# Predicated copy into the payload tile of PSUM during the VectorE set-up, just before the per-chunk pipeline starts

A Trainium2 kernel in raw Bass, reviewed for correctness before it was run.

## The reference

~~~python
import numpy as np
import jax
import jax.numpy as jnp
def _softmax(x, axis=-1):
    return jax.nn.softmax(x, axis=axis)
def _gelu(x):
    return jax.nn.gelu(x, approximate=True)
def _silu(x):
    return jax.nn.silu(x)
def _sigmoid(x):
    return jax.nn.sigmoid(x)
def _layernorm(x, axis=-1, eps=1e-05):
    m = jnp.mean(x, axis=axis, keepdims=True)
    v = jnp.var(x, axis=axis, keepdims=True)
    return (x - m) / jnp.sqrt(v + eps)
def _scatter_add(tgt, idx, src, axis=0):
    return tgt.at[idx].add(src)
def _segment_sum(src, seg, n):
    return jax.ops.segment_sum(src, seg, n)
kernel_name = 'mk_gnn_resnorm_d2_gnn_r8_fd6dff'
def setup_inputs(seed: int=0):
    np.random.seed(seed)
    _w = jnp.asarray
    def _rec_inputs():
        import jax
        import jax.numpy as jnp
        _gk = jax.random.key(seed)
        x = -0.0009044 + 1 * jax.random.normal(jax.random.fold_in(_gk, 1), (12500, 16), jnp.float32)
        src = jax.random.randint(jax.random.fold_in(_gk, 2), (400000,), 0, 12500, jnp.int32)
        dst = jax.random.randint(jax.random.fold_in(_gk, 3), (400000,), 0, 12500, jnp.int32)
        _o = jnp.argsort(dst, stable=True)
        src = src[_o]
        dst = dst[_o]
        edge_attr_16 = 0.000189758 + 1.00013 * jax.random.normal(jax.random.fold_in(_gk, 11), (400000, 16), jnp.float32)
        edge_attr_2 = jax.random.uniform(jax.random.fold_in(_gk, 12), (400000, 2), jnp.float32, 0.0, 1)
        return (x, src, dst, edge_attr_16, edge_attr_2)
    x, src, dst, edge_attr_16, edge_attr_2 = _rec_inputs()
    def _L0_gnn_setup():
        import jax, jax.numpy as jnp
        import numpy as np
        N_NODES = 12500
        N_EDGES = 400000
        N_CH = 16
        DT_MIN, DT_MAX = (0.01, 2.0)
        EPS = 1e-06
        key = jax.random.key(seed)
        k1, k2, k3 = jax.random.split(key, 3)
        u = jax.random.normal(k1, (N_NODES, N_CH), dtype=jnp.float32)
        edge_index = jax.random.randint(k2, (2, N_EDGES), 0, N_NODES, dtype=jnp.int64)
        edge_attr = jax.random.uniform(k3, (N_EDGES, 2), dtype=jnp.float32)
        dt = jnp.full((1,), 0.2, dtype=jnp.float32)
        g = jnp.full((1,), 9.81, dtype=jnp.float32)
        return {'u': u, 'edge_index': edge_index, 'edge_attr': edge_attr, 'dt': dt, 'g': g}
    _L0_gnn_all = _L0_gnn_setup()
    _L0_gnn_in = {k: v for k, v in _L0_gnn_all.items() if k in ('dt', 'g')}
    del _L0_gnn_all
    def _L1_gnn_setup():
        import jax, jax.numpy as jnp
        import numpy as np
        N_NODES = 12500
        N_EDGES = 400000
        D_FEAT = 16
        key = jax.random.key(seed)
        k1, k2, k3 = jax.random.split(key, 3)
        x = jax.random.normal(k1, (N_NODES, D_FEAT), dtype=jnp.float32)
        edge_index = jax.random.randint(k2, (2, N_EDGES), 0, N_NODES, dtype=jnp.int64)
        edge_attr = jax.random.normal(k3, (N_EDGES, D_FEAT), dtype=jnp.float32)
        return {'x': x, 'edge_index': edge_index, 'edge_attr': edge_attr}
    _L1_gnn_all = _L1_gnn_setup()
    _L1_gnn_in = {k: v for k, v in _L1_gnn_all.items() if k in ()}
    del _L1_gnn_all
    return {'x': x, 'src': src, 'dst': dst, 'edge_attr_16': edge_attr_16, 'edge_attr_2': edge_attr_2, 'L0_gnn_dt': _L0_gnn_in['dt'], 'L0_gnn_g': _L0_gnn_in['g']}
def reference(x, src, dst, edge_attr_16, edge_attr_2, L0_gnn_dt, L0_gnn_g):
    import jax
    import jax.numpy as jnp
    def _L0_gnn_ref(u, edge_index, edge_attr, dt, g):
        import jax, jax.numpy as jnp
        import numpy as np
        N_NODES = 12500
        N_EDGES = 400000
        N_CH = 16
        DT_MIN, DT_MAX = (0.01, 2.0)
        EPS = 1e-06
        src, dst = (edge_index[0], edge_index[1])
        N = u.shape[0]
        dx = jnp.maximum(edge_attr[:, 0], EPS)
        inv_dx = 1.0 / dx
        slope_e = edge_attr[:, 1] * inv_dx
        diff = (u[dst] - u[src]) * inv_dx[:, None]
        d1 = jax.ops.segment_sum(diff, dst, num_segments=N) - jax.ops.segment_sum(diff, src, num_segments=N)
        slope_edge = jnp.broadcast_to(slope_e[:, None], (slope_e.shape[0], u.shape[1]))
        S = jax.ops.segment_sum(slope_edge, dst, num_segments=N)
        dt_c = jnp.clip(dt, DT_MIN, DT_MAX)
        u_next = u - dt_c * (u * d1 + g * S)
        return u_next
    def _L1_gnn_ref(x, edge_index, edge_attr):
        import jax, jax.numpy as jnp
        import numpy as np
        N_NODES = 12500
        N_EDGES = 400000
        D_FEAT = 16
        nb_node = x.shape[0]
        dst = edge_index[1]
        sums = jax.ops.segment_sum(edge_attr, dst, num_segments=nb_node)
        counts = jax.ops.segment_sum(jnp.ones((edge_attr.shape[0],), dtype=edge_attr.dtype), dst, num_segments=nb_node)
        denom = jnp.where(counts > 0, counts, jnp.ones_like(counts))
        return sums / denom[:, None]
    edge_index = jnp.stack([src, dst])
    x = _layernorm(x + _L0_gnn_ref(x, edge_index, edge_attr_2, L0_gnn_dt, L0_gnn_g), axis=-1)
    x = _layernorm(x + _L1_gnn_ref(x, edge_index, edge_attr_16), axis=-1)
    return x
_drawn_inputs = setup_inputs
def setup_inputs(seed=0):
    import zlib
    import numpy as np
    out = dict(_drawn_inputs(seed))
    spreads = {}
    factors = {}
    for name, (base, spread) in spreads.items():
        noise = np.random.default_rng([zlib.crc32(name.encode()), seed]).standard_normal(out[name].shape)
        drawn = base * np.exp(spread * noise) if base else spread * noise
        out[name] = jnp.asarray(drawn.astype(out[name].dtype))
    for name, factor in factors.items():
        out[name] = (out[name] * factor).astype(out[name].dtype)
    return out
~~~

## The kernel before

This version passed the check below.

Parts that the change does not touch are left out, as marked.

~~~python
import concourse.bass as bass
from concourse import mybir
from contextlib import ExitStack
def gnn_kernel(nc, x, src, dst, edge_attr_16, edge_attr_2, dt_in, g_in, out):
    f32, bf16, f16, i32 = mybir.dt.float32, mybir.dt.bfloat16, mybir.dt.float16, mybir.dt.int32
    ALU = mybir.AluOpType
    ACT = mybir.ActivationFunctionType
    AX = mybir.AxisListType.X
    ds = bass.ds
    P = 128
    NODES, F = x.shape
    EDGES = src.shape[0]
    J = 25
    CH = P * J
    C = EDGES // CH
    assert C * CH == EDGES and C % 2 == 1 and C <= P and C >= 7
    LO = P // F
    HI = -(-NODES // LO)
    HB = -(-HI // 32) * 8
    HCOL = 4 * HB
    LASTB = HI - 3 * HB
    HOT = 3 * HB + -(-LASTB // 4) * 4
    assert 0 < LASTB <= HB and HOT <= HCOL
    WIN = 112
    PWIN = 64
    JA = 13
    PARTS = [(0, JA), (JA, J)]
    SPL = 3
    HLV = 2
    V = 2 * F + 2
    ONE = V - 1
    PADN = NODES + 140
    XR = 125
    XC = NODES // XR
    HT = -(-HI // P)
    FULLH = NODES // LO // P
    SIXTEENS = XR // 16 * 16
    RING, LEAD = 13, 12
    assert XR == C
    assert NODES <= 1 << 14 and WIN == 16 * 7 and PWIN == 1 << 6
    FAR = 1 << 15
    EPS = 1e-5
    xparts_d = nc.dram_tensor("xparts_d", [PADN, SPL * F], bf16, kind="Internal").ap()
    rel_d = nc.dram_tensor("rel_d", [C, CH], f16, kind="Internal").ap()
# ... lines 45 to 49 left out
    with ctx:
        def sb(name, shape, dt):
            return ctx.enter_context(nc.sbuf_tensor(name, shape, dt))
        def pb(name, shape, dt):
            return ctx.enter_context(nc.psum_tensor(name, shape, dt))
        def sem(name):
            return ctx.enter_context(nc.semaphore(name))
# ... lines 57 to 71 left out
        dst_rel2 = sb("dst_rel2", [P, J, 2], f16)
        lo_i = sb("lo_i", [P, J], i32)
        hi_i = sb("hi_i", [P, J], i32)
        hi_f = sb("hi_f", [P, 2, J], f32)
        lo_hot = sb("lo_hot", [P, J, LO], f16)
        SPREAD = J * HLV * LO * F
# ... lines 78 to 84 left out
        PARTW = SPL * V
# ... lines 86 to 120 left out
        QS = 8
        stage_tab = sb("stage_tab", [1, (C + 1) * QS], i32)
        gdt = sb("gdt", [P, 4], f32)
        ps_src = pb("ps_src", [P, 4, 512], f32)
        ps_x = pb("ps_x", [P, 3, 512], f32)
        ps_w = pb("ps_w", [P, 512], f32)
        PER = 10
        PAY0 = P // 2
        assert PAY0 + J * (F + 1) <= 512
        pay = ps_w[:, PAY0:PAY0 + J * (F + 1)].rearrange("p (j v) -> p j v", v=F + 1)
        x_dst = pay[:, :, 0:F]
        scaled = ps_x[:, 1, 0:J * F].rearrange("p (j f) -> p j f", f=F)
        left = ps_x[:, 2, 0:J * (F + 1)].rearrange("p (j v) -> p j v", v=F + 1)
        TPB = 512 * 4 // (P * 2)
        turned = ps_x[:, :, :].rearrange("p q n -> p (q n)").bitcast(bf16).rearrange("p (j e) -> p j e", e=P)
        turned_last = ps_w[:, 0:P // 2].bitcast(bf16)
        further_node = fin_mem[:, :].bitcast(bf16)[:, 0:J * P].rearrange("p (j e) -> p j e", e=P)
        x_rows = dst_sum[0:XR, 0:XC * F]
        x_rest = dst_sum[0:XR, XC * F:2 * XC * F].rearrange("p (n f) -> p n f", f=F)
        CLEAR = (2 * XC * F, 2 * XC * F + CH)
# ... lines 141 to 220 left out
        PAIRS = (C - 3) // 2
        def bc(ap, axis, n):
            u = ap.unsqueeze(axis)
            shape = list(u.shape)
# ... lines 225 to 236 left out
        HALF = LO // 2
        turned_src = ps_src[:, :, :].rearrange("p q (h m) -> p (q h) m", m=P)
        def fin_bank(h, half):
            return [ps_x[:, 0, :], ps_x[:, 1, :], ps_x[:, 2, :], ps_w][h % 2 * 2 + half]
        big = fin_mem
        NF = HT * P
# ... lines 243 to 255 left out
        TURN_AT, PART_AT = 3, 7
        TAIL = NODES * F - FULLH * P * P
        TROW, TCOL = TAIL // P, TAIL % P
        SUM_AT, ROWS_AT = 11, 6
        BANK_AT = ROWS_AT + PER // 2
        FIVES = J // 5
        EARLY = 3
        LATE_AT = {2: 1, 3: 1, 8: 2}
        PIECES = {2: ["x_of_dst"], 3: ["x_in", "rel2"], 4: ["dst_hot"], 5: ["diff"], 6: ["attr_left", "dst_hot"], 7: ["pay", "lo"],
                  8: ["dst_hot"], 9: ["scale", "dst_hot"], 10: ["scaled", "attr_parts"], 11: ["left", "dst_hot"], 12: ["parts"], 14: ["dst_rel"],
                  15: ["spread"], 16: ["spread"], 18: ["spread"], 19: ["spread"], 22: ["spread"], 23: ["spread"], 24: ["slope"]}
        FIRST_PIECES = {0: ["dst_rel", "slope"]}
        SECOND_PIECES = {0: ["attr_left", "rel2"] + ["dst_hot"] * 5 + ["attr_parts", "dst_rel", "x_of_dst", "x_in", "lo", "diff", "pay", "scale", "scaled", "left", "parts",
                            "slope"] + ["spread"] * 6}
        FIRST_HALF = ["dst_rel", "slope"]
        A_STEPS, B_STEPS, W_STEPS = 2, 21, 3
        NSTEP = A_STEPS + B_STEPS + W_STEPS
        HOTS_FREE, HOTS_READY = 5, 2
# ... lines 274 to 363 left out
        def _(pool):
# ... lines 365 to 381 left out
            AHEAD, GROUP = 10, 5
# ... lines 383 to 389 left out
            nc.gpsimd.tensor_tensor(attr.rearrange("p h (l f) -> p (h l) f", f=F),
                                    sum_f.rearrange("p h l v -> p (h l) v")[:, :, F + 1:2 * F + 1],
                                    bc(stat[:, 2 * HT * LO:3 * HT * LO], 2, F), ALU.mult).then_inc(attr_ready, 1)
        @block.scalar
        def _(act):
# ... lines 395 to 426 left out
            def finish(n, k, b, first=False):
# ... lines 428 to 430 left out
                if isinstance(n, int) and n == 0:
                    act.wait_ge(lo_ready, 1)
                    nc.scalar.copy(lo_rows[:, :, :, :], bc(lo_hot[:, :, :], 3, F)).then_inc(lo_rows_ready, 1)
                act.wait_ge(pay_ready, n + 1)
                nc.scalar.copy(parts[:, :, 0, 0:F + 1], pay[:, :, :]).then_inc(part0_ready, 1)
                act.wait_ge(scaled_ready, n + 1)
                if not (isinstance(n, int) and n == 0):
# ... lines 438 to 441 left out
                if not (isinstance(n, int) and n == 0):
                    act.wait_ge(lo_ready, n + 1)
                    nc.scalar.copy(lo_rows[:, :, :, :], bc(lo_hot[:, :, :], 3, F)).then_inc(lo_rows_ready, 1)
            def attr_parts(m, k, b, first=False):
                act.wait_ge(a16_loaded[b], k * 32 + 32)
# ... lines 447 to 491 left out
        def _(pe):
# ... lines 493 to 496 left out
            for part in range(2):
                nc.tensor.matmul(ps_x[0:1, 0, part * P:part * P + C], part_lim[0:C, part:part + 1], ident[0:C, 0:C], start=True, stop=True)
            for t in range(3):
                last = nc.tensor.matmul(ps_x[:, 1, t * P:t * P + C], ones[0:C, :], base_diag[0:C, t, 0:C], start=True, stop=True)
            last.then_inc(tab_sum, 1)
            pe.wait_ge(gi_done, 3)
# ... lines 503 to 508 left out
            def take_row(nodes, window, j):
                return nc.tensor.matmul(ps_x[:, j // PER, (j % PER) * SPL * F:(j % PER + 1) * SPL * F],
                                        nodes[0:WIN, j, :], window, start=True, stop=True)
            def take_rows(nodes, window):
# ... lines 513 to 540 left out
                pe.wait_ge(dst_hot_ready, 1)
                pe.wait_ge(parts_ready, 1)
                for j in range(J):
                    last = take_sum(j)
                last.then_inc(win_sum_ready, 1)
                further_sums(further_span(pe, 0, sum_tab))
            def further_sums(span):
                def more(g, first):
                    pe.wait_ge(more_dhot, g + 1)
                    further_sum().then_inc(more_sum, 1)
                further_in(pe, span, more)
            def first_matmul(out_bank, weights, moving, stop):
                return nc.tensor.matmul(out_bank, weights, moving, start=False, stop=stop)
            def matmul_again(out_bank, weights, moving, stop):
                return nc.tensor.add_instruction(mybir.InstMatmult(
                    name=nc.get_next_instruction_name(), engine=pe.engine, start_tensor_calc=False, stop_tensor_calc=stop,
                    tile_size=(P, P), tile_position=(0, 0), ldweights=False,
                    ins=[pe.lower_ap(moving), pe.lower_ap(weights)], outs=[pe.lower_ap(out_bank)]))
            def tile(c, j, stop, does_sums, does_rows):
                if j % HOTS_READY == 0:
                    pe.wait_ge(hi_hot_ready, c * J + j + min(HOTS_READY, J - j))
                for k in range(HLV):
                    weights = spread[:, j, k, :, :].rearrange("p l f -> p (l f)")
                    for q in range(4):
                        wide = HB if q < 3 else LASTB
                        last = (matmul_again if q else first_matmul)(ps_src[:, q, 0:wide], weights, hi_hot[:, slot(j), q * HB:q * HB + wide],
                                                                     stop and k == HLV - 1)
                    if k == HLV - 1:
                        last.then_inc(hi_hot_free, 1)
                    first, count = (0, 1) if k == 0 else (1, 2)
                    for s in range((j - SUM_AT) * 3 + first, (j - SUM_AT) * 3 + first + count):
                        if does_sums and 0 <= s < J:
                            one = take_sum(s)
                            if s == J - 1:
                                one.then_inc(win_sum_ready, 1)
                    r = (j - ROWS_AT) * 2 + k
                    if does_rows and 0 <= r < J:
                        one = take_row(node_of_dst, xwin[0:WIN, :], r)
                        if r == J - 1:
                            one.then_inc(x_dst_ready, 1)
            def turn_sums(h):
                n = min(P, HCOL - h * P)
                if h == 0:
                    pe.wait_ge(win_added, C)
                if h >= 2:
                    pe.wait_ge(fin_free, h - 1)
                for l in range(LO):
                    last = nc.tensor.transpose(fin_bank(h, l // HALF)[0:n, (l % HALF) * SPL * V:(l % HALF + 1) * SPL * V],
                                               dst_sum[0:SPL * V, h * P * LO + l:h * P * LO + l + (n - 1) * LO + 1:LO],
                                               ident[0:SPL * V, 0:SPL * V])
                last.then_inc(fin_dst, 1)
            def stage(c, finish, begin):
                if finish:
                    further_rows(c + 1)
                    span = further_span(pe, c + 1, sum_tab)
                for j in range(J):
                    if j % 5 == 0:
                        pe.wait_ge(spread_ready, c * FIVES + (j // 5 + 1))
                    if j == SUM_AT and finish:
                        pe.wait_ge(dst_hot_ready, c + 2)
                        pe.wait_ge(parts_ready, c + 2)
                        pe.wait_ge(win_added, c + 1)
                    if j == ROWS_AT and begin:
                        pe.wait_ge(win_loaded, c * 16 + 48)
                        pe.wait_ge(node_hot_ready, c + 3)
                        pe.wait_ge(x_dst_added, c + 2)
                    if j == BANK_AT and begin:
                        pe.wait_ge(parts_ready, c + 2)
                    tile(c, j, not finish and j == J - 1, finish, begin)
                    if j == SUM_AT + (J - 1) // 3 and finish:
                        further_sums(span)
                    if not finish and 0 <= j - TURN_AT < HT:
                        turn_sums(j - TURN_AT)
            pe.wait_ge(tables_ready, 1)
            x_of_dst(0)
            further_rows(0)
            pe.wait_ge(x_dst_added, 1)
            pe.wait_ge(parts_ready, 1)
            x_of_dst(1)
            window_sums_first()
            with pe.Fori(0, C - 2) as i:
                stage(i, True, True)
            stage(C - 2, True, False)
            stage(C - 1, False, False)
            nc.tensor.matmul(ps_w[0:1, 0:1], ident[:, 0:1], ident[:, 0:1], start=True, stop=True).then_inc(src_done, 1)
            for h in range(HT):
                n = min(P, HCOL - h * P)
                q = (h * P + n - 1) // HB
                pe.wait_ge(src_in[0], q // 2 + 1)
                if q:
                    pe.wait_ge(src_in[1], (q + 1) // 2)
                nc.tensor.transpose(turned_src[0:n, h if h < H2 else h + 8 - H2, :], src_t[:, h * P:h * P + n], ident[:, :]).then_inc(fin_ps, 1)
        @block.vector
        def _(dve):
            v = nc.vector
            count = [0]
            def step(ins):
                count[0] += 1
                ins.then_inc(dve_step, 1)
            def settle(base=0):
                dve.wait_ge(dve_step, base + count[0])
            v.memset(zeros[:, :], 0.0).then_inc(zeros_ready, 1)
            step(v.memset(ones[:, :], 1.0))
            v.memset(top[:, :], 0.0).then_inc(hi_hot_free, LEAD)
            v.memset(x_fin[:, FULLH, :], 0.0).then_inc(x_fin_clear, 1)
            step(v.memset(lim[:, :], 0.0))
            step(v.memset(stage_tab[:, :], 0))
            v.memset(dx[:, :], 0.0).then_inc(more_x, 1)
            v.memset(w[:, :], 0.0).then_inc(more_a, 1)
            v.memset(more_rel[:, :], 0.0).then_inc(more_b, 1)
            step(v.memset(parts_mem[:, :], 0.0))
            dve.wait_ge(gi_done, 3)
            step(v.tensor_copy(col_f[:, :], col_i[:, :]))
            step(v.tensor_copy(row_f[:, :], row_i[:, :]))
            v.tensor_scalar(row_neg[:, :], row_i[:, :], -1.0, None, ALU.mult).then_inc(row_neg_ready, 1)
            settle()
            step(v.memset(lim[:, 3:4], EPS))
            step(v.memset(parts[:, :, 0, ONE:ONE + 1], 1.0))
            step(v.tensor_scalar(ident[:, :], col_f[:, :], row_f[:, 0:1], None, ALU.is_equal))
            step(v.tensor_scalar(ident_b[:, :], col_f[:, :], row_f[:, 0:1], None, ALU.is_equal))
            step(v.tensor_scalar(before[:, :], col_f[:, :], row_f[:, 0:1], None, ALU.is_gt))
            settle()
            xr = x_rows.rearrange("p (n f) -> p n f", f=F)
            dve.wait_ge(x_loaded, 32)
            dve.wait_ge(xpart0_ready, 1)
            v.tensor_tensor(x_rest, xr, x_split[:, :, 0, :], ALU.subtract).then_inc(xrest_ready, 1)
            dve.wait_ge(dst_all_loaded, 32)
            for part, (lo, hi) in enumerate(PARTS):
                step(v.tensor_reduce(part_lim[0:C, part:part + 1], dst_all[:, lo * P:hi * P], AX, ALU.min))
            settle()
            step(v.tensor_tensor(lim[0:C, 0:1], part_lim[0:C, 0:1], part_lim[0:C, 1:2], ALU.min))
            dve.wait_ge(xrest_ready, 1)
            dve.wait_ge(xpart1_ready, 1)
            v.tensor_tensor(x_split[:, :, 2, :], x_rest, x_split[:, :, 1, :], ALU.subtract).then_inc(xparts_ready, 1)
            settle()
            for part, (lo, hi) in enumerate(PARTS):
                v.tensor_scalar(rel_split[:, lo * P:hi * P].rearrange("c (j p) -> c j p", p=P),
                                dst_all[:, lo * P:hi * P].rearrange("c (p j) -> c j p", p=P),
                                lim[0:C, 0:1], None, ALU.subtract).then_inc(rel_ready, 1)
            for part, (lo, hi) in enumerate(PARTS):
                v.tensor_reduce(part_lim[0:C, 2 + part:3 + part], dst_all[:, lo * P:hi * P], AX, ALU.max).then_inc(dst_max_ready, 1)
            step(v.tensor_scalar(part_off[0:C, :], part_lim[0:C, 0:2], lim[0:C, 0:1], None, ALU.subtract))
            step(v.tensor_scalar(base_diag[0:C, 0, 0:C], ident[0:C, 0:C], lim[0:C, 0:1], None, ALU.mult))
            dve.wait_ge(dst_max_ready, 2)
            step(v.tensor_tensor(lim[0:C, 1:2], part_lim[0:C, 2:3], part_lim[0:C, 3:4], ALU.max))
            step(v.tensor_tensor(part_i[0:C, :], part_lim[0:C, 2:4], part_lim[0:C, 0:2], ALU.subtract))
            settle()
            for part in range(2):
                step(v.tensor_scalar(base_diag[0:C, 1 + part, 0:C], ident[0:C, 0:C], part_off[0:C, part:part + 1], None, ALU.mult))
            step(v.tensor_tensor(more_i[0:C, 0:1], lim[0:C, 1:2], lim[0:C, 0:1], ALU.subtract))
            step(v.tensor_tensor(part_i[0:C, 0:1], part_i[0:C, 0:1], part_i[0:C, 1:2], ALU.max))
            settle()
            step(v.tensor_single_scalar(more_i[0:C, 1:2], more_i[0:C, 0:1], 4, ALU.arith_shift_right))
            step(v.tensor_single_scalar(part_i[0:C, 1:2], part_i[0:C, 0:1], PWIN.bit_length() - 1, ALU.arith_shift_right))
            settle()
            step(v.tensor_single_scalar(more_i[0:C, 0:1], more_i[0:C, 1:2], 9363, ALU.mult))
            step(v.tensor_single_scalar(part_i[0:C, 0:1], part_i[0:C, 1:2], 1, ALU.min))
            settle()
            step(v.tensor_single_scalar(more_i[0:C, 1:2], more_i[0:C, 0:1], 16, ALU.arith_shift_right))
            settle()
            step(v.tensor_single_scalar(more_i[0:C, 2:3], more_i[0:C, 1:2], 1, ALU.add))
            step(v.tensor_copy(more_f[0:C, 0:1], more_i[0:C, 1:2]))
            settle()
            v.tensor_tensor(more_f[0:C, 1:2], more_i[0:C, 2:3], part_i[0:C, 0:1], ALU.mult).then_inc(tab_sum, 1)
            dve.wait_ge(tab_sum, 2)
            by_stage = stage_tab[:, :].rearrange("o (s q) -> o q s", q=QS)
            for part in range(2):
                step(v.tensor_copy(by_stage[:, 5 + part, 1:C + 1], ps_x[0:1, 0, part * P:part * P + C]))
            step(v.tensor_copy(base_tab[0:1, 0:C], ps_w[0:1, 0:C]))
            step(v.tensor_copy(more_tab[0:1, 0:C + 1], ps_w[0:1, P:P + C + 1]))
            step(v.tensor_copy(sum_tab[0:1, 0:C + 1], ps_w[0:1, 2 * P:2 * P + C + 1]))
            settle()
            v.tensor_copy(bases_all[:, :, 0:C], ps_x[:, 1, 0:3 * P].rearrange("p (t c) -> p t c", c=P)[:, :, 0:C]).then_inc(tables_ready, 1)
            dve.wait_ge(tables_ready, 1)
            step(v.tensor_copy(by_stage[:, 0, 1:C + 1], sum_tab[0:1, 0:C]))
            step(v.tensor_copy(by_stage[:, 1, 0:C + 1], sum_tab[0:1, 0:C + 1]))
            step(v.tensor_copy(by_stage[:, 2, 0:C + 1], more_tab[0:1, 0:C + 1]))
            step(v.tensor_copy(by_stage[:, 3, 0:C], more_tab[0:1, 1:C + 1]))
            step(v.tensor_copy(by_stage[:, 4, 1:C + 1], base_tab[0:1, 0:C]))
            settle()
            start = count[0]
            def x_dst_add(out_t):
                for q in range(3):
                    n = min(PER, J - q * PER)
                    yield v.tensor_reduce(out_t[:, q * PER:q * PER + n, :],
                                          ps_x[:, q, 0:n * SPL * F].rearrange("p (j k f) -> p j f k", k=SPL, f=F), AX, ALU.add)
            done = {}
            COUNTS = (1 << 14) - 1
            assert C * (NODES // WIN + 1) <= COUNTS
            def load_stage(s):
                sums_first, sums_last, rows_first, rows_last, base, base_a, base_b = nc.values_load_multi_w_load_instructions(
                    stage_tab[0:1, ds(s * QS, QS - 1)], engines=[dve.engine])[1]
                done["window"] = (sums_first & COUNTS, sums_last & COUNTS)
                done["span"] = (rows_first & COUNTS, rows_last & COUNTS)
                done["base"] = base
                done["part_bases"] = (base_a, base_b)
            def finish(n, k, b, piece, base_step):
                def settle_here(mark=None):
                    dve.wait_ge(dve_step, base_step + (count[0] if mark is None else done[mark]))
                if piece == "x_of_dst":
                    if isinstance(n, int) and n == 0:
                        load_stage(n)
                    span = done["span"]
                    dve.wait_ge(x_dst_ready, n + 1)
                    dve.wait_ge(dst_rel_ready, n + 1)
                    if not (isinstance(n, int) and n == 0):
                        dve.wait_ge(win_added, n)
                    for ins in x_dst_add(x_dst):
                        step(ins)
                    if "window_rel" in done:
                        settle_here("window_rel")
                    step(v.tensor_scalar(more_rel[:, :], dst_rel[:, b, :], 0.0, None, ALU.add))
                    done["x"] = count[0]
                    def more(g, first):
                        settle_here()
                        dve.wait_ge(more_a, g * 5 + 1)
                        v.tensor_scalar(more_rel[:, :], more_rel[:, :], float(-WIN), None, ALU.add).then_inc(more_a, 1)
                        dve.wait_ge(more_a, g * 5 + 2)
                        v.tensor_tensor(more_node[:, :, :], bc(more_rel[:, :], 2, WIN), bc(col_f[:, 0:WIN], 1, J), ALU.is_equal).then_inc(more_hot, 1)
                        dve.wait_ge(more_x, g + 2)
                        for ins in x_dst_add(x_dst_more):
                            ins.then_inc(more_a, 1)
                        dve.wait_ge(more_a, g * 5 + 5)
                        v.tensor_tensor(x_dst[:, :, :], x_dst[:, :, :], x_dst_more[:, :, :], ALU.add).then_inc(more_a, 1)
                    further_in(dve, span, more)
                if piece == "attr_parts":
                    dve.wait_ge(attr_left_ready, n + 1)
                    dve.wait_ge(attr1_ready, n + 1)
                    v.tensor_tensor(parts[:, :, 2, F + 1:2 * F + 1], attr_rest[:, :, :], parts[:, :, 1, F + 1:2 * F + 1], ALU.subtract)
                if piece == "lo":
                    if isinstance(n, int) and n == 0:
                        dve.wait_ge(src_loaded[0], 32)
                    step(v.tensor_single_scalar(lo_i[:, :], src_i[:, b, :], LO - 1, ALU.bitwise_and))
                    step(v.tensor_single_scalar(hi_i[:, :], src_i[:, b, :], LO.bit_length() - 1, ALU.logical_shift_right))
                    settle_here()
                    step(v.tensor_copy(hi_f[:, b, :], hi_i[:, :]))
                    v.tensor_tensor(lo_hot[:, :, :], bc(lo_i[:, :], 2, LO), bc(col_i[:, 0:LO], 1, J), ALU.is_equal).then_inc(lo_ready, 1)
                if piece == "x_in":
                    settle_here("x")
                    dve.wait_ge(more_a, done["span"][1] * 5 + 1)
                    dve.sem_inc(x_dst_added, 1)
                if piece == "diff":
                    dve.wait_ge(slope_ready, n + 1)
                    step(v.tensor_copy(pay[:, :, F], slope[:, :]))
                    dve.wait_ge(gathered[b], (k + 1) * 16 * J)
                    xs = x_src[:, b, :].rearrange("p (j f) -> p j f", f=F)
                    step(v.tensor_tensor(x_dst[:, :, :], x_dst[:, :, :], xs, ALU.subtract))
                if piece == "pay":
                    settle_here()
                    v.tensor_tensor(pay[:, :, 0:F], x_dst, bc(w[:, :], 2, F), ALU.mult).then_inc(pay_ready, 1)
                if piece == "scale":
                    dve.wait_ge(part0_ready, n + 1)
                    step(v.tensor_reduce(top[:, :], pay[:, :, 0:F], AX, ALU.max, apply_absolute_value=True))
                    settle_here()
                    step(v.tensor_single_scalar(top[:, :].bitcast(i32), top[:, :].bitcast(i32), 0x7F800000, ALU.bitwise_and))
                    settle_here()
                    step(v.tensor_scalar(top[:, :].bitcast(i32), top[:, :].bitcast(i32), float(15 << 23), None, ALU.max))
                    settle_here()
                    step(v.tensor_scalar(unscale[:, :].bitcast(i32), top[:, :].bitcast(i32), -1.0, float(268 << 23), ALU.mult, ALU.add))
                    done["unscale"] = count[0]
                    step(v.tensor_scalar(scale[:, b, :].bitcast(i32), top[:, :].bitcast(i32), float(-(14 << 23)), None, ALU.add))
                if piece == "scaled":
                    settle_here("unscale")
                    v.tensor_tensor(scaled, pay[:, :, 0:F], bc(unscale[:, :], 2, F), ALU.mult).then_inc(scaled_ready, 1)
                if piece == "left":
                    dve.wait_ge(part0_ready, n + 1)
                    v.tensor_tensor(left, pay, parts[:, :, 0, 0:F + 1], ALU.subtract).then_inc(left_ready, 1)
                if piece == "parts":
                    dve.wait_ge(scaled_ready, n + 1)
                    dve.wait_ge(half0_ready, n + 1)
                    step(v.tensor_tensor(halves[:, :, 1, :], scaled, halves[:, :, 0, :], ALU.subtract))
                    done["half1"] = count[0]
                    settle_here()
                    dve.wait_ge(left_ready, n + 1)
                    dve.wait_ge(part1_ready, n + 1)
                    v.tensor_tensor(parts[:, :, 2, 0:F + 1], left, parts[:, :, 1, 0:F + 1], ALU.subtract).then_inc(parts_ready, 1)
                if piece == "rel2":
                    dve.wait_ge(dst_rel_ready, n + 1)
                    for part, (lo, hi) in enumerate(PARTS):
                        step(v.tensor_scalar(dst_rel2[:, lo:hi, :], bc(dst_rel[:, b, lo:hi], 2, 2), bases_all[:, 1 + part, ds(n, 1)], None, ALU.subtract))
                    done["rel2"] = count[0]
                if piece == "dst_hot":
                    at = done.setdefault(piece, 0)
                    done[piece] += 1
                    five = slice(at * 5, at * 5 + 5)
                    if at == 0:
                        settle_here("rel2")
                        if not (isinstance(n, int) and n == 0):
                            dve.wait_ge(win_sum_ready, n)
                    ins = v.tensor_tensor(dst_of_node[:, five, :].rearrange("p j (n t) -> p j n t", t=2),
                                          bc(col_h[:, 0:PWIN].rearrange("p (n t) -> p n t", t=2), 1, 5),
                                          bc(dst_rel2[:, five, :], 2, PWIN // 2), ALU.is_equal)
                    if at == FIVES - 1:
                        ins.then_inc(dst_hot_ready, 1)
                    else:
                        step(ins)
                if piece == "spread":
                    at = done.setdefault(piece, 0)
                    done[piece] += 1
                    if at == 0:
                        settle_here("half1")
                        dve.wait_ge(lo_rows_ready, n + 1)
                    spread_half(n, at // 2, at % 2)
                if piece == "attr_left":
                    attr_left(n, b)
            def attr_left(m, b):
                dve.wait_ge(attr0_ready, m + 1)
                v.tensor_tensor(attr_rest[:, :, :], a16[:, b, :].rearrange("p (j f) -> p j f", f=F),
                                parts[:, :, 0, F + 1:2 * F + 1], ALU.subtract).then_inc(attr_left_ready, 1)
            def add_window(n, b, base_step):
                span = done["window"]
                base = nc.s_assert_within(done["base"], 0, NODES - 1,
                                          skip_runtime_bounds_check_because="it is the least dst of a chunk")
                dve.wait_ge(win_sum_ready, n + 1)
                if not (isinstance(n, int) and n == 0):
                    dve.wait_ge(win_added, n)
                win_a, win_b = [dst_sum[0:PARTW, ds(nc.s_assert_within(part_base, 0, NODES - 1,
                                                                       skip_runtime_bounds_check_because="it is the least dst of a part"), PWIN)]
                                for part_base in done["part_bases"]]
                step(v.tensor_tensor(win_a, win_a, ps_w[0:PARTW, 0:PWIN], ALU.add))
                step(v.tensor_scalar(far[:, :], dst_rel2[:, :, 0], float(PWIN), float(FAR), ALU.is_lt, ALU.mult))
                dve.wait_ge(dve_step, base_step + count[0])
                v.tensor_tensor(win_b, win_b, ps_w[0:PARTW, PWIN:2 * PWIN], ALU.add).then_inc(win_added, 1)
                step(v.tensor_tensor(more_rel[:, :], dst_rel[:, b, :], far[:, :], ALU.add))
                def more(g, first):
                    dve.wait_ge(dve_step, base_step + count[0])
                    dve.wait_ge(win_added, n + 1)
                    dve.wait_ge(more_b, g * 2 + 1)
                    v.tensor_tensor(more_node[:, :, :], bc(more_rel[:, :], 2, WIN), bc(col_f[:, 0:WIN], 1, J), ALU.is_equal).then_inc(more_dhot, 1)
                    dve.wait_ge(more_dhot, g + 1)
                    v.tensor_scalar(more_rel[:, :], more_rel[:, :], float(-WIN), None, ALU.add).then_inc(more_b, 1)
                    dve.wait_ge(more_sum, g + 1)
                    wn = dst_sum[0:PARTW, ds(later(base, g, first, 0), WIN)]
                    v.tensor_tensor(wn, wn, ps_w[0:PARTW, 0:WIN], ALU.add).then_inc(more_b, 1)
                further_in(dve, span, more)
                dve.wait_ge(more_b, span[1] * 2 + 1)
                dve.sem_inc(window_done, 1)
            def spread_half(n, five, q):
                if q == 0 and isinstance(n, int) and n == 0:
                    dve.wait_ge(xparts_stored, 64)
                elif q == 0:
                    dve.wait_ge(hi_hot_free, n * J + (five * 5 + 5 + LEAD - J))
                tiles = slice(five * 5, five * 5 + 5)
                ins = v.tensor_tensor(spread[:, tiles, q, :, :], lo_rows[:, tiles, :, :], bc(halves[:, tiles, q, :], 2, LO), ALU.mult)
                if q == HLV - 1:
                    ins.then_inc(spread_ready, 1)
            def begin(m, k, b, piece, base_step):
                if piece == "dst_rel":
                    dve.wait_ge(dst_loaded[b], k * 32 + 32)
                    v.tensor_scalar(dst_rel[:, b, :], dst_i[:, b, :], base_all[:, ds(m, 1)], None, ALU.subtract).then_inc(dst_rel_ready, 1)
                if piece == "slope":
                    dve.wait_ge(a2_loaded[b], k * 32 + 32)
                    step(v.tensor_scalar(dx[:, :], a2[:, b, 0:2 * J:2], 1e-6, None, ALU.max))
                    dve.wait_ge(dve_step, base_step + count[0])
                    step(v.reciprocal(w[:, :], dx[:, :]))
                    dve.wait_ge(dve_step, base_step + count[0])
                    v.tensor_tensor(slope[:, :], a2[:, b, 1:2 * J:2], w[:, :], ALU.mult).then_inc(slope_ready, 1)
            def one_hot(c, b, j):
                if j % HOTS_FREE == 0:
                    dve.wait_ge(hi_hot_free, c * J + j + min(HOTS_FREE, J - j))
                v.tensor_scalar(hi_hot[:, slot(j), 0:HOT], col_h[:, 0:HOT], hi_f[:, b, j:j + 1], scale[:, b, j:j + 1],
# ... lines 902 to 970 left out
            G = HT * LO
# ... lines 972 to 985 left out
            op(v.tensor_scalar(mean, sums[:, :, F], gdt[:, 1:2], None, ALU.mult))
            op(v.tensor_tensor(k3, k3, bc(mean, 2, F), ALU.add))
            op(v.scalar_tensor_tensor(k3, k3, gdt[:, 3:4], x3, ALU.mult, ALU.add))
            dve.wait_ge(src_done, 1)
# ... lines 990 to 998 left out
            for n in range(2):
# ... lines 1000 to 1003 left out
                for i in range(2):
                    op(v.tensor_reduce(stats(3, i), blocks(u_all, i), AX, ALU.add))
                    op(v.tensor_scalar(stats(3, i), stats(3, i), 1.0 / F, None, ALU.mult))
                    v.tensor_tensor(blocks(u_all, i), blocks(u_all, i), bc(stats(3, i), 2, F), ALU.subtract).then_inc(centred, 1)
                for i in range(2):
                    dve.wait_ge(squared, n * 2 + i + 1)
                    v.tensor_reduce(stats(0, i), blocks(tmp_all, i), AX, ALU.add).then_inc(var_ready, 1)
                for i in range(2):
                    dve.wait_ge(std_ready, n * 2 + i + 1)
                    op(v.reciprocal(stats(4, i), stats(1, i)))
                    ins = v.tensor_tensor(blocks(u_all, i), blocks(u_all, i), bc(stats(4, i), 2, F), ALU.mult)
                    op(ins) if n == 0 else ins.then_inc(out_ready, 1)
_INS = ['x', 'src', 'dst', 'edge_attr_16', 'edge_attr_2', 'L0_gnn_dt', 'L0_gnn_g']
def kernel(**inputs):
# ... lines 1018 to 1023 left out
    for name in _INS:
        a = _np.ascontiguousarray(inputs[name])
        arrays[f"in_{name}_dram"] = a
        args.append(nc.dram_tensor(f"in_{name}_dram", a.shape, _mybir.dt.from_np(a.dtype), kind="ExternalInput").ap())
    out = nc.dram_tensor("out_0_dram", inputs['x'].shape, _mybir.dt.float32, kind="ExternalOutput").ap()
# ... lines 1029 to 1032 left out
~~~

## The change

The change adds one VectorE `copy_predicated` to the set-up phase. It writes the first two tiles of `pay` in PSUM under an integer mask broadcast from `lo_i`, and takes its data from a broadcast row of `ps_x`. It exercises the predicated form with a PSUM destination and a PSUM source on storage that the pipeline refills before use. A `settle()` on each side keeps the instruction apart from its VectorE neighbours.

~~~diff
--- before.py
+++ after.py
@@ -717,8 +717,10 @@
             step(v.tensor_copy(by_stage[:, 2, 0:C + 1], more_tab[0:1, 0:C + 1]))
             step(v.tensor_copy(by_stage[:, 3, 0:C], more_tab[0:1, 1:C + 1]))
             step(v.tensor_copy(by_stage[:, 4, 1:C + 1], base_tab[0:1, 0:C]))
             settle()
+            step(v.copy_predicated(pay[:, 0:2, 0:F], bc(lo_i[:, 0:2], 2, F), bc(ps_x[:, 0, 0:F], 1, 2)))
+            settle()
             start = count[0]
             def x_dst_add(out_t):
                 for q in range(3):
                     n = min(PER, J - q * PER)
~~~

## The check

The check is the build for the chip, then a run in the instruction-level simulator with its race detector on. The run must end, and the outputs must be finite and agree with the reference within bounds. The ways it can end:

A. it passes
B. a data race: two accesses to the same memory (SBUF, PSUM or DRAM) that nothing orders, a PSUM bank conflict among them
C. a semaphore race: a wait that different increments can meet, or an increment or clear that is not ordered with a wait and can change what the wait sees
D. deadlock or hang: instructions wait on each other for ever, whether the build finds the cycle, the simulator stops, or the run times out
E. NaN or inf turns up in an output or on the way
F. wrong values: finite, but they differ from the reference by more than the check allows
G. a read of memory that was never written or still holds another tile's data, or an access out of bounds
H. the build refuses the kernel: no space, an operand or instruction that the hardware rules do not allow, or a check of the builder such as low-precision accumulation
I. the chip stops the program with an error

## The review, before the run

**`ps_x` bank 0 (least trusted).** The new instruction reads `ps_x[:, 0, 0:F]` on all 128 partitions. Before the change, VectorE's last set-up read of `ps_x` was the copy into `bases_all`. That copy carries `.then_inc(tables_ready, 1)`, and its completion hands `ps_x` to TensorE.

TensorE does `pe.wait_ge(tables_ready, 1)` and then `x_of_dst(0)`. The first `take_row` writes `ps_x[:, 0, 0:48]`, since `SPL * F` = 48, and ten rows go into bank 0. The new read covers columns 0 to 15 of that bank and is issued after `tables_ready` has already reached 1.

`step()` increments only `dve_step`, and `settle()` is a VectorE wait, so neither holds TensorE back. The remaining inputs of `x_of_dst(0)` appear to be the loaded window and the node one-hots. Both derive from tables and `rel_split` data finished earlier. No visible wait on that path needs a VectorE increment made after the new instruction.

The likely timing is favourable: five small copies run against a window DMA. Timing is not an ordering, however. The Trainium skill's PSUM page also makes a TensorE write and a VectorE read on one bank and quadrant a collision.

**`lo_i` as the mask.** Its only visible writer is the `"lo"` piece of `finish`, which runs after `start = count[0]`. At the new line the tensor has no visible writer, so the mask holds the simulator's fill. That pattern is probably non-zero, which makes the predicate true.

**Data contents.** Visible set-up matmuls into bank 0 write only `ps_x[0:1, 0, ...]`, which is partition 0. The `ps_x[:, 1, ...]` products go to bank 1. Partitions 1 to 127 of the source row are therefore probably unwritten, and a true mask would copy NaN into `pay`. A simulator that stops on a non-finite result or an unwritten read would stop here, before TensorE reaches the bank.

**Whether the copied values survive.** `x_dst` is `pay[:, :, 0:F]`, and `x_dst_add` rewrites all 25 tiles in three reductions (10, 10 and 5) before `diff` or `pay` uses them. Column F is outside the written slice. A wrong final value is unlikely.

**`ps_w` on the output side.** `pay` starts at column 64 of `ps_w`. The copies of `base_tab`, `more_tab` and `sum_tab` read columns of that bank, but they are settled earlier. TensorE's set-up writes there are ordered by `dve.wait_ge(tab_sum, 2)`. The first window sums wait for `parts_ready`, so this side is safe in the usual case where no further window is needed.

**Operand rules.** The shapes agree: output, mask and data are all [128, 2, 16]. The output is fp32, so the narrow-write PSUM rule does not apply. Only the data comes from PSUM, so the rule of at most one PSUM tensor input, on the Trainium skill's PSUM page, holds if the destination is not counted as an input. All start partitions are 0, so the start-partition comparison for `CopyPredicated` passes. A signed `int32` mask and zero-step broadcasts are the remaining build risk, because no other line of the kernel uses this instruction.

**Semaphore counts.** `step()` adds one to `count[0]` and one increment to `dve_step`. `start = count[0]` is taken afterwards, so the loop bases shift with it. `settle()` waits for exactly that count, so no deadlock appears.

**Ranking.** If the build accepts the mask and the simulator lets unwritten bytes through into storage that is later overwritten, the unordered TensorE write over the row being read is the first failure.

A 0.08, B 0.33, C 0.01, D 0.01, E 0.11, F 0.01, G 0.20, H 0.24, I 0.01.

Forecast: B

## The result

The version read memory that it had not written, or went out of bounds.

~~~text
RuntimeError: Attempt to read data for sbuf tensor lo_i (id: 20) accessed memory that's uninitialized
~~~

## The repair

A later version passed the same check. Against the failing version:

~~~diff
--- before.py
+++ after.py
@@ -704,27 +704,27 @@
             v.tensor_tensor(more_f[0:C, 1:2], more_i[0:C, 2:3], part_i[0:C, 0:1], ALU.mult).then_inc(tab_sum, 1)
             dve.wait_ge(tab_sum, 2)
             by_stage = stage_tab[:, :].rearrange("o (s q) -> o q s", q=QS)
             for part in range(2):
                 step(v.tensor_copy(by_stage[:, 5 + part, 1:C + 1], ps_x[0:1, 0, part * P:part * P + C]))
             step(v.tensor_copy(base_tab[0:1, 0:C], ps_w[0:1, 0:C]))
             step(v.tensor_copy(more_tab[0:1, 0:C + 1], ps_w[0:1, P:P + C + 1]))
             step(v.tensor_copy(sum_tab[0:1, 0:C + 1], ps_w[0:1, 2 * P:2 * P + C + 1]))
             settle()
+            step(v.copy_predicated(pay[:, 0:2, 0:F], bc(col_i[:, 0:2], 2, F), bc(ps_x[:, 1, 0:F], 1, 2)))
+            settle()
             v.tensor_copy(bases_all[:, :, 0:C], ps_x[:, 1, 0:3 * P].rearrange("p (t c) -> p t c", c=P)[:, :, 0:C]).then_inc(tables_ready, 1)
             dve.wait_ge(tables_ready, 1)
             step(v.tensor_copy(by_stage[:, 0, 1:C + 1], sum_tab[0:1, 0:C]))
             step(v.tensor_copy(by_stage[:, 1, 0:C + 1], sum_tab[0:1, 0:C + 1]))
             step(v.tensor_copy(by_stage[:, 2, 0:C + 1], more_tab[0:1, 0:C + 1]))
             step(v.tensor_copy(by_stage[:, 3, 0:C], more_tab[0:1, 1:C + 1]))
             step(v.tensor_copy(by_stage[:, 4, 1:C + 1], base_tab[0:1, 0:C]))
-            settle()
-            step(v.copy_predicated(pay[:, 0:2, 0:F], bc(lo_i[:, 0:2], 2, F), bc(ps_x[:, 0, 0:F], 1, 2)))
             settle()
             start = count[0]
             def x_dst_add(out_t):
                 for q in range(3):
                     n = min(PER, J - q * PER)
                     yield v.tensor_reduce(out_t[:, q * PER:q * PER + n, :],
                                           ps_x[:, q, 0:n * SPL * F].rearrange("p (j k f) -> p j f k", k=SPL, f=F), AX, ALU.add)
             done = {}
             COUNTS = (1 << 14) - 1
~~~

## Which parts matter

Each of these was run through the same check:

- only the part of the repair at lines 713 to 713 (from `v.tensor_copy(bases_all[:, :, 0:C], ps_x[:, 1, 0:3 * P].rearrange("p (`) of the failing version: read memory that it had not written, or went out of bounds, as before
- only the part of the repair at lines 720 to 721 (from `settle()`) of the failing version: passed the check

## Why

The added instruction uses `lo_i` as its mask before anything has written it:

`step(v.copy_predicated(pay[:, 0:2, 0:F], bc(lo_i[:, 0:2], 2, F), bc(ps_x[:, 0, 0:F], 1, 2)))`

`lo_i` is allocated by `lo_i = sb("lo_i", [P, J], i32)`, which reserves space and writes nothing. Its only printed writer is in the `"lo"` piece of `finish`: `step(v.tensor_single_scalar(lo_i[:, :], src_i[:, b, :], LO - 1, ALU.bitwise_and))`. That piece belongs to the pipeline, and for chunk 0 it first waits with `dve.wait_ge(src_loaded[0], 32)`. The pipeline's step counting begins at `start = count[0]`, which stands after the new line.

VectorE therefore reaches the predicated copy with `lo_i` untouched. The mask operand covers columns 0 and 1 of `lo_i` on 128 partitions, repeated 16 times by `bc(..., 2, F)`. The simulator refused the read: "Attempt to read data for sbuf tensor lo_i (id: 20) accessed memory that's uninitialized". The message also rules out that the lines left out had already written all the bytes read.

The `settle()` before the instruction does not help. It waits for VectorE steps already issued, and none of those writes `lo_i`.

The runs of parts decide which lines of the repair matter. The part at lines 720 to 721, which takes out the added copy and one of the two `settle()` calls around it, passed alone. The part at line 713, which adds a predicated copy before the `bases_all` copy and leaves the old one in place, failed as before. So removing the old instruction is the cure, and a real one, because the premature read is gone.

The line inserted at 713 is not needed to pass. It keeps a predicated copy in the kernel with sound operands. Its mask is `col_i`, which VectorE reads only after `dve.wait_ge(gi_done, 3)` and has already used in `step(v.tensor_copy(col_f[:, :], col_i[:, :]))`. Its data is `ps_x[:, 1, 0:F]`, which the matmul with `ones[0:C, :]` writes on every partition in columns 0 to 124 for `t` = 0. It also stands before the copy that increments `tables_ready`, so TensorE has not yet been given `ps_x`. The full repair passed, so a predicated copy with a broadcast integer mask, a PSUM destination and PSUM data is accepted by the build and the simulator here.

The evidence does not settle whether the old instruction had further faults. Its data operand, `ps_x[:, 0, 0:F]`, is written on partition 0 alone by the printed set-up matmuls. The old line also stands after `tables_ready` is raised, when TensorE may begin `x_of_dst(0)`. Either might have stopped the run once `lo_i` was written; the failing run ended before showing it. Changing only the mask of the old line to `col_i` was not run.

## On a chip

By the code, the unwritten mask alone should do little harm to the output: it only decides whether `pay[:, 0:2, 0:F]` is altered, and `x_dst_add` rewrites all of `x_dst` before use. The same instruction's read of `ps_x` bank 0 after `tables_ready` is a separate risk, since the Trainium skill's PSUM page says a VectorE read that meets a TensorE write in one bank and quadrant raises `PSUM_COLLISION` and mostly returns wrong data. Whether the two would overlap in time was not run.

## The review in hindsight

The review found the cause but chose another letter. It traced `lo_i` to the `"lo"` piece after `start = count[0]` and saw no earlier writer.

The step that went wrong came next: "the mask holds the simulator's fill. That pattern is probably non-zero, which makes the predicate true." This assumed that an integer operand full of fill would be consumed and the instruction would go on. The simulator refused the read of unwritten memory itself, so the value of the mask did not come into play.

The review then wrote that a simulator that stops on an unwritten read "would stop here, before TensorE reaches the bank", yet its forecast rested on the opposite case, in which unwritten bytes pass through. The list of endings names a read of memory that was never written, and program order makes that read certain here. The missing write of `lo_i` is met on every run as soon as VectorE executes the line, whatever TensorE does; the `ps_x` race needs a second engine to arrive. That certainty should have put G above B. The concern over `ps_x` bank 0 has support in the code but was not what stopped the run. The build risk, given 0.24, did not come about.

## What to carry to other kernels

When an instruction is added to a set-up phase, find for every operand that it reads, masks included, the line that writes it, and check that this line comes earlier in execution and that a wait or an explicit drain orders it before the read; an allocation or a writer inside a later piece does not count. The simulator refused an unwritten integer mask when it was read, although the copied data would have been overwritten before use. Among several suspicions about one instruction, give most weight to the one that program order alone makes certain. A wait on the engine's own earlier steps does not supply a write that nothing has made.
